# A change to a kernel

A Trainium2 kernel in raw Bass. Each change is traced through the code before it is run; then its result is given, and at the end why.

## The inputs

From the reference program:

~~~python
kernel_name = 'mk_seq_preln_d2_jaxref_r8_b31a83'
~~~

The reference program's inputs, by name, type and shape:

~~~text
L0_attn_x: float32 [16, 256, 128]
L0_attn_Wqkv: float32 [128, 384]
L0_attn_bqkv: float32 [384]
L0_attn_Wout: float32 [128, 128]
L0_attn_bout: float32 [128]
L0_ffn_wf: float32 [128, 128]
L0_ffn_uf: float32 [128, 128]
L0_ffn_bf: float32 [128]
L0_ffn_wi: float32 [128, 128]
L0_ffn_ui: float32 [128, 128]
L0_ffn_bi: float32 [128]
L0_ffn_wc: float32 [128, 128]
L0_ffn_uc: float32 [128, 128]
L0_ffn_bc: float32 [128]
L0_ffn_wo: float32 [128, 128]
L0_ffn_uo: float32 [128, 128]
L0_ffn_bo: float32 [128]
L0_ffn_in_c: float32 [128]
L1_attn_w_qkv: float32 [384, 128]
L1_attn_w_out: float32 [128, 128]
L1_ffn_Wr: float32 [128, 16]
L1_ffn_br: float32 [16]
L1_ffn_W1: float32 [16, 128, 256]
L1_ffn_b1: float32 [16, 256]
L1_ffn_W2: float32 [16, 256, 128]
L1_ffn_b2: float32 [16, 128]
~~~

## The kernel

This version passes the check below. Parts that the changes do not touch are left out, as marked.

~~~python
from contextlib import ExitStack
import concourse.bass as bass
from concourse import mybir
F32 = mybir.dt.float32
BF16 = mybir.dt.bfloat16
I32 = mybir.dt.int32
U32 = mybir.dt.uint32
ALU = mybir.AluOpType
ACT = mybir.ActivationFunctionType
AX = mybir.AxisListType
P = 128
B = 16
S = 256
D = 128
H = 16
HD = D // H
TT = S // P
EPS = 1e-5
NG = 4
RING = 3
PARTS = 3
PAIRS = PARTS * PARTS * HD
# ... lines 23 to 30 stand in the diff
class Signal:
    def __init__(self, nc, ctx, name, per=1):
        self.sem = ctx.enter_context(nc.semaphore(name))
        self.per = per
    def at(self, b, part=None):
        value = b * self.per + (self.per if part is None else part)
        assert not isinstance(value, int) or value > 0
        return value
    def due(self, b, part=None):
        value = b * self.per + (self.per if part is None else part)
        return not isinstance(value, int) or value > 0
def steady(eng, t):
    eng.nop(nofuse=True)
def newton_steps(t, pool, root, mark, b):
    y, u, v = root[:, 0, :], root[:, 1, :], root[:, 3, :]
    j = 0
    for _ in range(NEWTON):
# ... lines 48 to 53 left out
        steady(pool, t)
# ... lines 55 to 58 left out
def constants(pool, t, w):
# ... lines 60 to 79 left out
    for step, (op, base, sign) in enumerate(((ALU.is_ge, 0, 1), (ALU.is_ge, HD - 1, -1))):
        m = w["kv_mask"][:, 0:D].rearrange("p (h d) -> p h d", d=HD)
        pool.affine_select(out=m, in_=m, compare_op=op, fill=0.0, base=base, pattern=[[-HD * sign, H], [0, HD]],
                           channel_multiplier=sign).then_inc(t["consts"].sem, 1)
        pool.affine_select(out=w["kv_mask"][:, D:D + H], in_=w["kv_mask"][:, D:D + H], compare_op=op, fill=0.0, base=base,
                           pattern=[[-HD * sign, H]], channel_multiplier=sign).then_inc(t["consts"].sem, 1)
        pool.wait_ge(t["consts"].sem, 5 + 2 * step)
def attention_and_recurrence(nc, ctx, t, out_dbg=None):
    def sb(name, shape, dt=F32):
        return ctx.enter_context(nc.sbuf_tensor(name, shape, dt))
    def sig(name, per=1):
        return Signal(nc, ctx, name, per)
    with ExitStack() as scope:
        def psum(name, cols=512):
            return scope.enter_context(nc.psum_tensor(name, [P, cols], F32))
        def tmp(name, shape, dt=F32):
            return scope.enter_context(nc.sbuf_tensor(name, shape, dt))
        X, XN2T, state = t["X"], t["XN2T"], t["state"]
        ident, ident16 = t["ident"], t["ident16"]
        Wqkv, Wout = tmp("Wqkv", [P, 3 * D]), tmp("Wout", [P, D])
        Wqk = tmp("Wqk", [P, 2, D])
        bqk, bqk_s = tmp("bqk", [P, 2]), tmp("bqk_s", [P, 2])
# ... lines 102 to 105 left out
        stats1, mv1 = [tmp(f"stats1_{r}", [P, TT, 6]) for r in range(RING)], [tmp(f"mv1_{r}", [P, TT, 2]) for r in range(RING)]
        stats2, mv2 = [tmp(f"stats2_{r}", [P, TT, 6]) for r in range(RING)], [tmp(f"mv2_{r}", [P, TT, 2]) for r in range(RING)]
        root1, root2 = [tmp(f"root1_{r}", [P, 5, TT]) for r in range(RING)], [tmp(f"root2_{r}", [P, 5, TT]) for r in range(RING)]
        xn1 = [tmp(f"xn1_{r}", [P, TT, D]) for r in range(RING)]
        xn1T = [tmp(f"xn1T_{r}", [P, S]) for r in range(RING)]
        qk = [tmp(f"qk_{r}", [P, 2, S]) for r in range(RING)]
        part = tmp("part", [P, 2, PARTS, S], BF16)
        rest = tmp("rest", [P, 2, S])
        QS = [tmp(f"QS_{r}", [P, H, S], BF16) for r in range(RING)]
        KS = [tmp(f"KS_{r}", [P, H, S], BF16) for r in range(RING)]
        V = [tmp(f"V_{r}", [P, TT, H, 32]) for r in range(RING)]
        negmax = tmp("negmax", [P, TT, H])
# ... lines 118 to 124 stand in the diff
        onT = tmp("onT", [P, S])
        xb = [tmp(f"xb_{r}", [P, TT, D]) for r in range(RING)]
        xn2 = [tmp(f"xn2_{r}", [P, TT, D]) for r in range(RING)]
# ... lines 128 to 130 left out
        p_exp = [psum(f"p_exp{i}", 1024) for i in range(2)]
        p_max = [psum(f"p_max{i}") for i in range(2)]
        p_out = psum("p_out")
        p_misc = psum("p_misc")
        scratch = [nc.dram_tensor(f"scratch_{r}", [2, PARTS, HD, H * S], BF16).ap() for r in range(RING)]
        x_in = [sig(f"x_in{i}") for i in range(3)]
        w_in = sig("w_in", 16 * (8 + HD))
        consts = t["consts"]
        turned = sig("turned", 2)
        setup_done, ones_set = sig("setup_done", 5), sig("ones_set", 2)
        stats_a = sig("stats_a", 4)
        seed_a = sig("seed_a", 3)
        newton_a = sig("newton_a", 4 * NEWTON)
        norm_a = sig("norm_a", 2)
        xnT_p = sig("xnT_p")
        xnT_s = sig("xnT_s")
        qk_p = sig("qk_p")
        qk_s = sig("qk_s", 4)
        v_p = sig("v_p")
        v_s = sig("v_s")
        split = sig("split", 3)
        parts_out = sig("parts_out", 16)
        stack_in = sig("stack_in", 16 * (1 + PARTS))
        max_p = sig("max_p", 16)
        max_s = sig("max_s", 16)
        msplit = sig("msplit", 5)
        maxT_p = sig("maxT_p")
# ... lines 158 to 161 left out
        pv_p = sig("pv_p", 8)
# ... lines 163 to 181 left out
        gc_s = sig("gc_s")
# ... lines 183 to 195 left out
        def active(n, lag):
            return not isinstance(n, int) or 0 <= n - lag < B
        def at(n, first):
            return isinstance(n, int) and n == first
        block = scope.enter_context(nc.Block())
        @block.sync
        def _(sp):
# ... lines 203 to 210 stand in the diff
            sp.dma_start(Wout[:, :], t["Wout"]).then_inc(w_in.sem, 16)
            sp.dma_start(gates_w[:, :, :], t["gates_w"]).then_inc(w_in.sem, 16)
            sp.dma_start(gates_u[:, :, :], t["gates_u"]).then_inc(w_in.sem, 16)
            sp.dma_start(gates_b[:, :], t["gates_b"]).then_inc(w_in.sem, 16)
            sp.dma_start(c_start[:, :], t["in_c"]).then_inc(w_in.sem, 16)
            sp.dma_start(X[:, 4:2 * B, :], xv[:, 4:2 * B, :]).then_inc(x_in[2].sem, 16)
            def iteration(n, r):
                for step in range(5):
                    for dst, src in t["w2_loads"][2 * step:2 * step + 2] if at(n, step + 1) else []:
# ... lines 220 to 227 stand in the diff
                        .then_inc(parts_out.sem, 16)
                if active(n, 1):
                    b, q = n - 1, (r - 1) % RING
                    sp.wait_ge(maxT_s.sem, maxT_s.at(b))
                    sp.wait_ge(stack_in.sem, stack_in.at(b))
                    for i in range(PARTS):
                        sp.dma_start(QS[q][PADDED + i:PADDED + i + 1, :, :], maxT[i * H:(i + 1) * H, :])\
                            .then_inc(maxrow_in.sem, 16)
                if active(n, -1):
                    b, q = n + 1, (r + 1) % RING
                    sp.wait_ge(parts_out.sem, parts_out.at(b))
                    if isinstance(n, int) and b < RING:
# ... lines 240 to 245 stand in the diff
                        sp.dma_start(QS[q][k * ROWS_IN:(k + 1) * ROWS_IN, :, :], scratch[q][0].rearrange("m d c -> d m c")).then_inc(stack_in.sem, 16)
                steady(sp, t)
            pipeline(sp, iteration)
        @block.gpsimd
        def _(pool):
            constants(pool, t, t["w2"])
            def setup():
                pool.wait_ge(w_in.sem, w_in.at(0))
                pool.tensor_scalar(bqk_s[:, :], bqk[:, :], SCALE, None, ALU.mult).then_inc(setup_done.sem, 1)
                pool.memset(zeros[:, :], 0.0).then_inc(setup_done.sem, 1)
                pool.tensor_scalar(gates_uh[:, :, :], gates_u[:, :, :], 0.5, None, ALU.mult).then_inc(setup_done.sem, 1)
                pool.tensor_scalar(gates_bh[:, :], gates_b[:, :], 0.5, None, ALU.mult).then_inc(setup_done.sem, 1)
                pool.wait_ge(setup_done.sem, 4)
                pool.tensor_scalar(state[:, :], zeros[:, :], c_start[:, 0:1], 2.0, ALU.add, ALU.mult)\
                    .then_inc(setup_done.sem, 1)
            def layer_norm(b, mv, root, dst, nw, nm):
                wide = lambda m: m.rearrange("p (i o) -> p i o", o=1).broadcast_to([P, TT, D])
                pool.wait_ge(nw.sem, nw.at(b))
                steady(pool, t)
                pool.tensor_tensor(dst[:, :, :], X[:, bass.ds(2 * b, 2), :], wide(mv[:, :, 0]), ALU.subtract).then_inc(nm.sem, 1)
                pool.wait_ge(nm.sem, nm.at(b, 1))
# ... lines 267 to 280 stand in the diff
                    pool.wait_ge(qk_s.sem, qk_s.at(b))
                    if parts_out.due(b - 1):
                        pool.wait_ge(parts_out.sem, parts_out.at(b - 1))
                    pool.tensor_tensor(rest[:, :, :], qk[q][:, :, :], part[:, :, 0, :], ALU.subtract).then_inc(split.sem, 1)
                    pool.wait_ge(split.sem, split.at(b, 1))
                    steady(pool, t)
# ... lines 287 to 292 stand in the diff
                        pool.wait_ge(x1_s.sem, x1_s.at(b - RING))
                    steady(pool, t)
# ... lines 295 to 297 left out
                if active(n, 3):
                    b, q = n - 3, (r - 3) % RING
                    pool.wait_ge(seed_b.sem, seed_b.at(b))
                    newton(root2[q], newton_b, b)
                    if xn2T_p.due(b - RING):
                        pool.wait_ge(xn2T_p.sem, xn2T_p.at(b - RING))
                    layer_norm(b, mv2[q], root2[q], xn2[q], newton_b, norm_b)
            pipeline(pool, iteration)
        @block.vector
        def _(dve):
            for r in range(RING):
                dve.memset(V[r][:, :, :, :], 0.0).then_inc(t["v_set"].sem, 1)
            dve.wait_ge(t["v_set"].sem, 3)
            for r in range(RING):
                dve.memset(V[r][:, :, :, HD:HD + 1], 1.0).then_inc(t["v_set"].sem, 1)
            dve.wait_ge(t["v_set"].sem, 6)
            def layer_stats(b, stats, mv, root, st, sd, prev_norm):
                steady(dve, t)
# ... lines 316 to 319 left out
                for i in range(TT):
                    dve.wait_ge(st.sem, st.at(b, 1 + i))
                    steady(dve, t)
# ... lines 323 to 331 left out
            def row_max(b, u):
                i, hp = u // 8, u % 8
                dve.wait_ge(max_p.sem, max_p.at(b, u + 1))
                if u == 0:
                    if msplit.due(b - 1):
                        dve.wait_ge(msplit.sem, msplit.at(b - 1))
                dve.tensor_reduce(negmax[:, i, 2 * hp:2 * hp + 2], p_max[u % 2][:, :].rearrange("p (h k) -> p h k", h=2),
                                  AX.X, ALU.max, negate=True).then_inc(max_s.sem, 1)
            def split_max(b):
# ... lines 341 to 346 left out
                dve.tensor_tensor(maxrest[:, :, :], negmax[:, :, :], hs[0], ALU.subtract).then_inc(msplit.sem, 1)
# ... lines 348 to 350 left out
                dve.tensor_tensor(hs[2], maxrest[:, :, :], hs[1], ALU.subtract).then_inc(msplit.sem, 2)
            def step_cell(b):
# ... lines 353 to 357 left out
                dve.wait_ge(gc_s.sem, gc_s.at(b))
# ... lines 359 to 363 left out
            def quotient(b, i):
# ... lines 365 to 367 left out
                heads = p_misc[:, :].rearrange("p (h c) -> p h c", c=32)
                dve.reciprocal(rz[:, i, :], heads[:, :, HD]).then_inc(rz_s.sem, 1)
                dve.wait_ge(rz_s.sem, rz_s.at(b, i + 1))
                dve.tensor_tensor(on[:, i, :].rearrange("p (h d) -> p h d", d=HD), heads[:, :, 0:HD],
                                  rz[:, i, :].rearrange("p (h o) -> p h o", o=1).broadcast_to([P, H, HD]), ALU.mult)\
                    .then_inc(on_s.sem, 1)
            def iteration(n, r):
# ... lines 375 to 408 stand in the diff
                        dve.wait_ge(x1_s.sem, x1_s.at(b))
                        layer_stats(b, stats2[q], mv2[q], root2[q], stats_b, seed_b, norm_b)
                    if s == 3 and active(n, 3):
                        quotient(n - 3, 1)
                    if s == 0 and active(n, 5):
                        step_cell(n - 5)
# ... lines 415 to 423 stand in the diff
                               ACT.Copy).then_inc(turned.sem, 1)
            def iteration(n, r):
                for s in range(8):
                    if s == 0 and active(n, -1):
                        b, q = n + 1, (r + 1) % RING
                        act.wait_ge(xnT_p.sem, xnT_p.at(b))
                        if v_p.due(b - RING):
                            act.wait_ge(v_p.sem, v_p.at(b - RING))
                        act.activation(xn1T[q][:, :], p_misc[:, 0:S], ACT.Copy).then_inc(xnT_s.sem, 1)
                    if s == 1 and active(n, -1):
                        b, q = n + 1, (r + 1) % RING
                        act.wait_ge(qk_p.sem, qk_p.at(b))
                        if parts_out.due(b - 1):
                            act.wait_ge(parts_out.sem, parts_out.at(b - 1))
                        if split.due(b - 1):
                            act.wait_ge(split.sem, split.at(b - 1))
                        if at(b, 0):
                            act.wait_ge(setup_done.sem, 1)
                        for j, sc in enumerate((SCALE, 1.0)):
                            for dst in (qk[q][:, j, :], part[:, j, 0, :]):
                                act.activation(dst, p_misc[:, j * S:(j + 1) * S], ACT.Identity,
                                               bias=(bqk_s if j == 0 else bqk)[:, j:j + 1], scale=sc).then_inc(qk_s.sem, 1)
                    if s == 4 and active(n, 3):
                        b = n - 3
                        act.wait_ge(onT_p.sem, onT_p.at(b))
                        if proj_p.due(b - 1):
                            act.wait_ge(proj_p.sem, proj_p.at(b - 1))
                        act.activation(onT[:, :], p_misc[:, 0:S], ACT.Copy).then_inc(onT_s.sem, 1)
                    if s == 5 and active(n, 4):
# ... lines 453 to 456 left out
                        act.activation(xn2T[:, :], p_misc[:, 0:S], ACT.Copy).then_inc(xn2T_s.sem, 1)
                        act.activation(XN2T[:, b, :], p_misc[:, 0:S], ACT.Copy).then_inc(xn2T_k.sem, 1)
                    if s == 6 and active(n, 1):
# ... lines 460 to 463 left out
                        act.activation(maxT[:, :], p_misc[0:PARTS * H, 0:S // 2].bitcast(BF16), ACT.Copy).then_inc(maxT_s.sem, 1)
                    if s == 7 and active(n, 4):
# ... lines 466 to 469 left out
                        for j in range(2):
                            act.activation(gate[:, j, :], p_misc[:, j * S:(j + 1) * S], ACT.Tanh, bias=gates_bh[:, j:j + 1], scale=0.5)\
                                .then_inc(gfi_s.sem, 1)
                    if active(n, 2):
# ... lines 474 to 482 stand in the diff
                    if s == 0 and active(n, 3):
                        copy_out(n - 3, r, 3)
                    if s == 7 and active(n, 4):
                        b = n - 4
                        act.wait_ge(gc_p.sem, gc_p.at(b))
                        act.activation(gate[:, 2, :], p_misc[:, 0:S], ACT.Tanh, bias=gates_b[:, 2:3]).then_inc(gc_s.sem, 1)
            def copy_out(b, q, g):
                act.wait_ge(pv_p.sem, pv_p.at(b, 2 * g + 2))
# ... lines 491 to 493 left out
                act.activation(OT[q][:, g, :], p_out[:, 0:S], ACT.Copy).then_inc(OT_s.sem, 1)
            pipeline(act, iteration)
        @block.tensor
        def _(pe):
            def scores(b, q, s):
                g, kt = s // 2, s % 2
                if prob_s.due(b, s - 1):
                    pe.wait_ge(prob_s.sem, prob_s.at(b, s - 1))
                for j in range(4):
                    h = 4 * g + j
                    mm = pe.matmul(p_exp[s % 2][:, j * S:(j + 1) * S], KS[q][:, h, kt * P:(kt + 1) * P], QS[q][:, h, :],
                                   start=True, stop=True)
                mm.then_inc(score_p.sem, 1)
            def weigh(b, q, s):
                g, kt = s // 2, s % 2
                if prob_s.due(b, s + 1):
                    pe.wait_ge(prob_s.sem, prob_s.at(b, s + 1))
                if s == 0:
                    pe.wait_ge(v_s.sem, v_s.at(b))
                if kt == 0:
# ... lines 514 to 520 stand in the diff
                i, hp = u // 8, u % 8
                if max_s.due(b, u - 1):
                    pe.wait_ge(max_s.sem, max_s.at(b, u - 1))
                for j in range(2):
                    h = 2 * hp + j
                    mm = pe.matmul(p_max[u % 2][:, j * S:(j + 1) * S], QS[q][0:PADDED, h, i * P:(i + 1) * P], KS[q][0:PADDED, h, :],
                                   start=True, stop=True)
                mm.then_inc(max_p.sem, 1)
            def turn(src, n_tiles=TT):
                for i in range(n_tiles):
                    mm = pe.transpose(p_misc[:, i * P:(i + 1) * P], src[:, i, :], ident[:, :])
                return mm
            def misc(n, r, at_slot):
                b3, b4, q3, q4 = n - 3, n - 4, (r - 3) % RING, (r - 4) % RING
                if at_slot == "0" and active(n, -1):
                    c, qc = n + 1, (r + 1) % RING
                    pe.wait_ge(norm_a.sem, norm_a.at(c))
                    if active(n, 5):
# ... lines 539 to 546 stand in the diff
                if at_slot == "1" and active(n, -1):
                    c, qc = n + 1, (r + 1) % RING
                    pe.wait_ge(xnT_s.sem, xnT_s.at(c))
                    if at(c, 0):
                        pe.wait_ge(turned.sem, turned.at(0))
                    for j in range(2):
# ... lines 553 to 564 stand in the diff
                    if i:
# ... lines 566 to 573 stand in the diff
                    for g in range(NG):
                        mm = pe.transpose(p_misc[:, g * P:(g + 1) * P], OT[q3][:, g, i * P:(i + 1) * P], ident[:, :])
                    mm.then_inc(OQ_p.sem, 1)
# ... lines 577 to 579 left out
                if at_slot == "4b" and active(n, 3):
                    pe.wait_ge(onT_s.sem, onT_s.at(b3))
                    for i in range(TT):
                        mm = pe.matmul(p_misc[:, i * P:(i + 1) * P], onT[:, i * P:(i + 1) * P], Wout[:, :], start=True, stop=True)
                    mm.then_inc(proj_p.sem, 1)
                if at_slot == "5" and active(n, 4):
# ... lines 586 to 588 left out
                    else:
                        if gc_s.due(n - 5):
                            pe.wait_ge(gc_s.sem, gc_s.at(n - 5))
                    turn(xn2[q4]).then_inc(xn2T_p.sem, 1)
                if at_slot == "6" and active(n, 1):
                    if msplit.due(n - 1):
                        pe.wait_ge(msplit.sem, msplit.at(n - 1))
                    if active(n, 4):
                        pe.wait_ge(xn2T_s.sem, xn2T_s.at(b4))
                        pe.wait_ge(xn2T_k.sem, xn2T_k.at(b4))
# ... lines 599 to 605 stand in the diff
                                          maxpart[:, i, :, :].rearrange("p k h -> p (k h)"), ident16[:, :])
                    mm.then_inc(maxT_p.sem, 1)
                if at_slot == "6b" and active(n, 4):
# ... lines 609 to 614 left out
                    for j in range(2):
                        pe.matmul(p_misc[:, j * S:(j + 1) * S], gates_w[:, j, :], xn2T[:, :], start=True, stop=False)
                        mm = pe.matmul(p_misc[:, j * S:(j + 1) * S], gates_uh[:, j, :], state[:, :], start=False, stop=True)
                    mm.then_inc(gfi_p.sem, 1)
                if at_slot == "7b" and active(n, 4):
                    pe.wait_ge(gfi_s.sem, gfi_s.at(b4))
                    pe.matmul(p_misc[:, 0:S], gates_w[:, 2, :], xn2T[:, :], start=True, stop=False)
                    pe.matmul(p_misc[:, 0:S], gates_uh[:, 2, :], state[:, :], start=False, stop=True).then_inc(gc_p.sem, 1)
            def iteration(n, r):
                q1, q2 = (r - 1) % RING, (r - 2) % RING
                if at(n, -1):
                    pe.wait_ge(w_in.sem, w_in.at(0))
                    pe.wait_ge(consts.sem, t["n_consts"])
                if at(n, 1):
# ... lines 629 to 641 stand in the diff
                            if maxrow_in.due(n - 2):
                                pe.wait_ge(maxrow_in.sem, maxrow_in.at(n - 2))
                        scores(n - 2, q2, s)
# ... lines 645 to 654 stand in the diff
HID = 256
TOP = 2
TOKENS = B * S
# ... lines 658 to 667 left out
def linear_attention_and_routing(nc, ctx, t):
    def sig(name, per=1):
        return Signal(nc, ctx, name, per)
    with ExitStack() as scope:
        def psum(name, cols=512):
            return scope.enter_context(nc.psum_tensor(name, [P, cols], F32))
        def tmp(name, shape, dt=F32):
            return scope.enter_context(nc.sbuf_tensor(name, shape, dt))
# ... lines 676 to 681 left out
        KVones = [tmp(f"KVones_{r}", [P, TT, D + H]) for r in range(PAIR)]
# ... lines 683 to 692 left out
        KVm = tmp("KVm", [P, D + H])
        qfT = tmp("qfT", [P, S])
        den, on3, on3T = tmp("den", [P, TT, H]), tmp("on3", [P, TT, D]), tmp("on3T", [P, S])
# ... lines 696 to 731 left out
        def active(n, lag):
            return not isinstance(n, int) or 0 <= n - lag < B
        def at(n, first):
            return isinstance(n, int) and n == first
# ... lines 736 to 743 left out
        def plan_tiles(dve):
# ... lines 745 to 754 left out
            then(dve.tensor_tensor(full[:, :], count[:, :], w["region"][:, :], ALU.subtract))
# ... lines 756 to 766 left out
            then(dve.tensor_tensor(prevt[:, :], w["iota_t"][:, 0:1], prevt[:, :], ALU.subtract))
# ... lines 768 to 789 left out
        def _(sp):
# ... lines 791 to 793 left out
            for dst, src in t["w3_loads"]:
                sp.dma_start(dst[tuple(slice(None) for _ in dst.shape)], src).then_inc(w["loaded3"].sem, 16)
# ... lines 796 to 802 left out
        def _(pool):
# ... lines 804 to 810 left out
            for r in range(PAIR):
                pool.memset(KVones[r][:, :, D:D + H], 1.0).then_inc(s2.sem, 1)
# ... lines 813 to 818 left out
            pool.tensor_tensor(brest[:, :], w["b_all"][:, :], bparts[:, 0, :], ALU.subtract).then_inc(bsplit.sem, 1)
# ... lines 820 to 822 left out
            pool.tensor_tensor(brest[:, :], brest[:, :], bparts[:, 1, :], ALU.subtract).then_inc(bsplit.sem, 1)
            pool.wait_ge(bsplit.sem, bsplit.at(0, 5))
            pool.tensor_copy(bparts[:, 2, :], brest[:, :]).then_inc(bsplit.sem, 1)
            def iteration(n, r):
                o = 1 - r
                if active(n, 5):
# ... lines 829 to 836 left out
                    steady(pool, t)
# ... lines 838 to 841 left out
                if active(n, 4) and not (isinstance(n, int) and n - 4 < PAIR):
                    b = n - 4
                    pool.wait_ge(sent.sem, sent.at(b - PAIR))
                    steady(pool, t)
                    pool.tensor_scalar(pay[r][:, :, :, D + 1].bitcast(I32), pay[r][:, :, :, D + 1].bitcast(I32), float(PAIR * TOP * TT), None, ALU.add)\
                        .then_inc(ids_up.sem, 1)
                if active(n, 4):
                    b = n - 4
                    pool.wait_ge(nm4.sem, nm4.at(b))
                    steady(pool, t)
# ... lines 852 to 861 left out
        def _(dve):
            def root_step(m, r, step):
# ... lines 864 to 866 left out
                newton = step - 3
# ... lines 868 to 877 left out
                elif step == 1:
                    dve.wait_ge(sd.sem, sd.at(m, 1))
                    dve.tensor_scalar(u.bitcast(U32), v.bitcast(U32), 1, None, ALU.logical_shift_right).then_inc(sd.sem, 1)
                elif step == 2:
                    dve.wait_ge(sd.sem, sd.at(m, 2))
                    dve.tensor_scalar(y.bitcast(I32), u.bitcast(I32), -1.0, float(MAGIC), ALU.mult, ALU.add).then_inc(sd.sem, 1)
                elif newton < 3 * NEWTON:
                    if newton:
                        dve.wait_ge(nw.sem, nw.at(m, newton))
                    else:
                        dve.wait_ge(sd.sem, sd.at(m))
                    if newton % 3 == 0:
                        dve.tensor_tensor(u, y, y, ALU.mult).then_inc(nw.sem, 1)
                    elif newton % 3 == 1:
# ... lines 892 to 899 left out
            def iteration(n, r):
# ... lines 901 to 946 left out
                if active(n, 0):
                    dve.wait_ge(x2_s.sem, x2_s.at(n))
                    steady(dve, t)
                    for i in range(TT):
                        dve.bn_stats(stats3[r][:, i, :], X[:, 2 * n + i, :]).then_inc(st3.sem, 1)
                if active(n, 3):
                    b = n - 3
                    dve.wait_ge(x3_s.sem, x3_s.at(b))
                    steady(dve, t)
                    for i in range(TT):
                        dve.bn_stats(stats4[o][:, i, :], X[:, 2 * b + i, :]).then_inc(st4.sem, 1)
                if active(n, 0):
# ... lines 959 to 961 left out
                    steady(dve, t)
                    for i in range(TT):
                        dve.bn_aggr(mv[r][:, i, :], stats3[r][:, i, :]).then_inc(st3.sem, 1)
                if active(n, 3):
# ... lines 966 to 969 left out
                    steady(dve, t)
# ... lines 971 to 991 left out
                if active(n, 1):
                    qkp = p_qkv[:, :].rearrange("p (i c) -> p i c", i=TT)[:, :, 0:2 * D]
                    halves = [x.rearrange("p i (g a d) -> p i g a d", a=2, d=HD // 2) for x in (qkp, t2[:, :, :], w["sinf"][:, :, :])]
# ... lines 995 to 1011 left out
                if active(n, 2):
# ... lines 1013 to 1016 left out
                    dve.tensor_tensor(KVm[:, :], p_kvo[:, 0:D + H], w["kv_mask"][:, :], ALU.mult).then_inc(kv_s.sem, 1)
# ... lines 1018 to 1048 left out
                if active(n, 2):
# ... lines 1050 to 1053 left out
                    dve.tensor_scalar(den[:, :, :], outs[:, :, D:D + H], 1e-6, None, ALU.max).then_inc(o_s.sem, 1)
# ... lines 1055 to 1072 left out
                if active(n, 2):
                    b = n - 2
                    dve.wait_ge(o_s.sem, o_s.at(b, 2))
                    dve.tensor_tensor(on3[:, :, :].rearrange("p i (h d) -> p i h d", d=HD), outs[:, :, 0:D].rearrange("p i (h d) -> p i h d", d=HD),
                                      wide(den[:, :, :].rearrange("p i (h o) -> p i h o", o=1), [P, TT, H, HD]), ALU.mult).then_inc(o_s.sem, 1)
# ... lines 1078 to 1095 left out
        def _(act):
            act.wait_ge(uc_ready.sem, 1)
            act.activation(UC[:, :], p_u[:, 0:S], ACT.Identity, bias=w["bo"][:, 0:1]).then_inc(uc_ready.sem, 1)
            def iteration(n, r):
                o = 1 - r
                if active(n, 1):
# ... lines 1102 to 1106 left out
                    for i in range(TT):
                        act.activation(xn3[o][:, i, :], X[:, 2 * b + i, :], ACT.Identity, bias=root[o][:, 2, i:i + 1],
                                       scale=root[o][:, 0, i:i + 1]).then_inc(nm3.sem, 1)
# ... lines 1110 to 1126 left out
                if active(n, 2):
# ... lines 1128 to 1131 left out
                    act.activation(ex[:, :, :], rot[r][:, :, :], ACT.Exp).then_inc(el_s.sem, 1)
                    act.activation(rl[:, :, :], rot[r][:, :, :], ACT.Relu).then_inc(el_s.sem, 1)
                if active(n, 4):
# ... lines 1135 to 1140 left out
                    for i in range(TT):
                        act.activation(pay[r][:, :, i, 0:D], X[:, bass.ds(2 * b + i, 1), :].broadcast_to([P, TOP, D]), ACT.Identity,
                                       bias=root[o][:, 2, TT + i:TT + i + 1], scale=root[o][:, 0, TT + i:TT + i + 1]).then_inc(nm4.sem, 1)
# ... lines 1144 to 1175 left out
        def _(pe):
# ... lines 1177 to 1183 left out
            def turn(dst, src):
                for i in range(TT):
                    mm = pe.transpose(dst[:, i * P:(i + 1) * P], src[:, i, 0:P], ident[:, :])
                return mm
            def iteration(n, r):
# ... lines 1189 to 1205 left out
                if active(n, 3):
# ... lines 1207 to 1210 left out
                    for i in range(TT):
                        mm = pe.matmul(p_u[:, i * P:(i + 1) * P], on3T[:, i * P:(i + 1) * P], w["Wout2"][:, :], start=True, stop=True)
                    mm.then_inc(u_p.sem, 1)
# ... lines 1214 to 1231 left out
                if active(n, 4):
# ... lines 1233 to 1236 left out
                    for i in range(TT):
                        pe.matmul(p_r[:, i * E:(i + 1) * E], xn4T[:, i * P:(i + 1) * P], w["Wr"][:, :], start=True, stop=False)
                        mm = pe.matmul(p_r[:, i * E:(i + 1) * E], w["one_row"][:, :], w["br"][:, :], start=False, stop=True)
                    mm.then_inc(lg_p.sem, 1)
                if active(n, 2):
# ... lines 1242 to 1246 left out
                    for i in range(TT):
                        mm = pe.matmul(p_kvo[:, 0:D + H], feat[r][:, i, D:2 * D], KVones[r][:, i, :], start=(i == 0), stop=(i == 1))
                    mm.then_inc(kv_p.sem, 1)
# ... lines 1250 to 1257 left out
                if active(n, 2):
# ... lines 1259 to 1261 left out
                    for i in range(TT):
                        mm = pe.matmul(p_kvo[:, i * S:i * S + D + H], qfT[:, i * P:(i + 1) * P], KVm[:, :], start=True, stop=True)
                    mm.then_inc(o_p.sem, 1)
# ... lines 1265 to 1281 left out
def experts(nc, ctx, t):
    def sig(name, per=1):
        return Signal(nc, ctx, name, per)
    with ExitStack() as scope:
        def psum(name, cols=512):
            return scope.enter_context(nc.psum_tensor(name, [P, cols], F32))
        def tmp(name, shape, dt=F32):
            return scope.enter_context(nc.sbuf_tensor(name, shape, dt))
        w, X, ident, disp, back = t["w2"], t["X"], t["ident"], t["disp"], t["back"]
# ... lines 1291 to 1416 left out
        def _(pe):
# ... lines 1418 to 1420 left out
            def step(i, k, r):
                if i is not None:
# ... lines 1423 to 1425 left out
                    for h in range(2):
                        mm = pe.transpose(p_x[r % 2][:, h * P:(h + 1) * P], rows[r][:, h, 0:D], ident[:, :])
                    mm.then_inc(x_p.sem, 1)
                for j, q, _ in behind(i, k, r, 1):
# ... lines 1430 to 1434 left out
                    for h in range(2):
                        for c in range(2):
                            dst = p_hid[q % 2][:, (2 * h + c) * P:(2 * h + c + 1) * P]
                            pe.matmul(dst, w["bp"][:, bass.ds(es[h], 1), c * P:(c + 1) * P].rearrange("p o c -> p (o c)"), w["ones16"][:, :],
                                      start=True, stop=False)
                            mm = pe.matmul(dst, w1[q][:, h, c * P:(c + 1) * P], xT[q][:, h * P:(h + 1) * P], start=False, stop=True)
                    mm.then_inc(hid_p.sem, 1)
                for j, q, _ in behind(i, k, r, 2):
# ... lines 1443 to 1446 left out
                    for h in range(2):
                        dst = p_y[q % 2][:, h * D:(h + 1) * D]
# ... lines 1449 to 1453 left out
                    mm.then_inc(y_p.sem, 1)
            pipeline(pe, step)
def program(nc, x, Wqkv, bqk, bv, Wout, bout, gates_w, gates_u, gates_b, in_c, wo, uo, bo, Wqkv2, Wout2, Wr, br, W1, W2, b2, cosf, sinf, out):
    with ExitStack() as ctx:
# ... lines 1458 to 1463 left out
        t["disp"] = nc.dram_tensor("disp", [E * REGION + P, ROW], F32).ap()
        t["back"] = nc.dram_tensor("back", [TOP * TOKENS, D], F32).ap()
# ... lines 1466 to 1469 left out
                           before=sb("before", [P, P], BF16), ones16=sb("ones16", [P, P], BF16), iota_e=sb("iota_e", [P, E]),
# ... lines 1471 to 1480 left out
        w.update(W1=sb("W1", [P, E, HID + 2]), W2=sb("W2", [P, E, 2, D]), bp=sb("bp", [P, E, HID + D], BF16), b_all=sb("b_all", [E, HID + D]),
                 fill=sb("fill", [P, ROW]))
# ... lines 1483 to 1524 left out
~~~

## The check

Each version is built for the chip and then run in the instruction-level simulator with its race detector on. The run must end, and the outputs must be finite and agree with the reference within bounds. A version can fail by a data race, a semaphore race, a deadlock, NaN or inf, wrong values, a read of memory that it has not written, or a refusal by the build. The simulator fills memory that was never written with NaN and refuses most reads of bytes that still belong to an earlier tile.

## Change 1, to the kernel above

~~~diff
--- before.py
+++ after.py
@@ -23,8 +23,7 @@
 ROWS_IN = PARTS * HD
 PADDED = 96
 SCALE = HD ** -0.5
-MAX_BEFORE = range(3)
-MAX_AT = [range(a, b) for a, b in ((3, 5), (5, 7), (7, 9), (9, 11), (11, 14), (14, 16), (16, 16), (16, 16))]
+MAX_AT = [range(2 * ((s + 4) % 8), 2 * ((s + 4) % 8) + 2) for s in range(8)]
 MAGIC = 0x5F3759DF
 NEWTON = 3
 TWO_ONES = 1.0 + 0x3F80 / 2 ** 23
@@ -118,7 +117,7 @@
         maxrest = tmp("maxrest", [P, TT, H])
         maxpart = tmp("maxpart", [P, TT, PARTS, H], BF16)
         maxT = tmp("maxT", [PARTS * H, S], BF16)
-        probs = [tmp(f"probs_{r}", [P, 4, S]) for r in range(2)]
+        probs = [tmp(f"probs_{r}", [P, 4, S]) for r in range(4)]
         OT = [tmp(f"OT_{r}", [P, NG, S]) for r in range(RING)]
         rz = tmp("rz", [P, TT, H])
         on = tmp("on", [P, TT, D])
@@ -203,8 +202,6 @@
             xv = t["x_dram"].rearrange("(n p) d -> p n d", p=P)
             sp.dma_start(X[:, 0:2, :], xv[:, 0:2, :]).then_inc(x_in[0].sem, 16)
             sp.dma_start(Wqkv[:, :], t["Wqkv"]).then_inc(w_in.sem, 16)
-            for d in range(HD):
-                sp.dma_start(bqk[d * H:(d + 1) * H, :], t["bqk"].rearrange("(h d) j -> d h j", d=HD)[d]).then_inc(w_in.sem, 16)
             sp.dma_start(bv[:, :], t["bv"].partition_broadcast(P)).then_inc(w_in.sem, 16)
             sp.dma_start(bo[:, :], t["bout"].partition_broadcast(P)).then_inc(w_in.sem, 16)
             sp.dma_start(X[:, 2:4, :], xv[:, 2:4, :]).then_inc(x_in[1].sem, 16)
@@ -220,8 +217,6 @@
                         sp.dma_start(dst[tuple(slice(None) for _ in dst.shape)], src).then_inc(t["w2"]["loaded"].sem, 16)
                 if active(n, -1):
                     b, q = n + 1, (r + 1) % RING
-                    if stack_in.due(b - 1):
-                        sp.wait_ge(stack_in.sem, stack_in.at(b - 1))
                     sp.wait_ge(qk_s.sem, qk_s.at(b))
                     sp.wait_ge(split.sem, split.at(b))
                     sp.dma_start(scratch[q].rearrange("j i d (h t) -> (d h) (j i) t", t=S), part[:, :, :, :].rearrange("p j i t -> p (j i) t"))\
@@ -240,6 +235,8 @@
                         sp.wait_ge(ones_set.sem, ones_set.at(b))
                     if score_p.due(b - RING):
                         sp.wait_ge(score_p.sem, score_p.at(b - RING))
+                    if stack_in.due(b - 1):
+                        sp.wait_ge(stack_in.sem, stack_in.at(b - 1))
                     keys = scratch[q][1].rearrange("k (d o) c -> (k d) o c", o=1)
                     sp.dma_start(KS[q][0:PAIRS, :, :], keys.broadcast_to([ROWS_IN, PARTS, H * S])).then_inc(stack_in.sem, 16)
                     for k in range(PARTS):
@@ -267,14 +264,7 @@
                 pool.tensor_tensor(dst[:, :, :], dst[:, :, :], wide(root[:, 0, :]), ALU.mult).then_inc(nm.sem, 1)
             newton = lambda root, mark, b: newton_steps(t, pool, root, mark, b)
             def iteration(n, r):
-                if active(n, -2):
-                    pool.wait_ge(seed_a.sem, seed_a.at(n + 2))
-                    q = (r + 2) % RING
-                    newton(root1[q], newton_a, n + 2)
-                    if xnT_p.due(n + 2 - RING):
-                        pool.wait_ge(xnT_p.sem, xnT_p.at(n + 2 - RING))
-                    layer_norm(n + 2, mv1[q], root1[q], xn1[q], newton_a, norm_a)
-                if at(n, -2):
+                if at(n, -1):
                     setup()
                 if active(n, -1):
                     b, q = n + 1, (r + 1) % RING
@@ -287,6 +277,13 @@
                     pool.tensor_copy(part[:, :, 1, :], rest[:, :, :]).then_inc(split.sem, 1)
                     pool.wait_ge(split.sem, split.at(b, 2))
                     pool.tensor_tensor(part[:, :, 2, :], rest[:, :, :], part[:, :, 1, :], ALU.subtract).then_inc(split.sem, 1)
+                if active(n, -2):
+                    pool.wait_ge(seed_a.sem, seed_a.at(n + 2))
+                    q = (r + 2) % RING
+                    newton(root1[q], newton_a, n + 2)
+                    if xnT_p.due(n + 2 - RING):
+                        pool.wait_ge(xnT_p.sem, xnT_p.at(n + 2 - RING))
+                    layer_norm(n + 2, mv1[q], root1[q], xn1[q], newton_a, norm_a)
                 if active(n, 2):
                     b, q = n - 2, (r - 2) % RING
                     if x1_s.due(b - RING):
@@ -375,34 +372,27 @@
                 for i in range(3):
                     if at(n, i - 2):
                         dve.wait_ge(x_in[i].sem, 16)
-                for q in range(RING):
-                    if at(n, q - 2):
-                        dve.memset(QS[q][64:, :, :].bitcast(F32), 0.0).then_inc(ones_set.sem, 1)
-                        dve.memset(KS[q][64:, :, :].bitcast(F32), TWO_ONES).then_inc(ones_set.sem, 1)
                 for s in range(8):
-                    units = [lambda u=u: row_max(n - 1, u) for u in MAX_AT[s]] if active(n, 1) else []
-                    if s == 7 and active(n, 0):
-                        units = [lambda u=u: row_max(n, u) for u in MAX_BEFORE]
-                    units += [lambda: None] * (3 - len(units))
+                    lag = 1 if s < 4 else 0
+                    units = [lambda u=u: row_max(n - lag, u) for u in MAX_AT[s]] if active(n, lag) else [lambda: None] * 2
                     units[0]()
                     if s == 2 and active(n, 0):
                         dve.wait_ge(v_p.sem, v_p.at(n))
                         if pv_p.due(n - RING):
                             dve.wait_ge(pv_p.sem, pv_p.at(n - RING))
-                        dve.tensor_tensor(V[r][:, :, :, 0:HD], p_misc[:, 0:S].rearrange("p (i h d) -> p i h d", i=TT, d=HD),
+                        dve.tensor_tensor(V[r][:, :, :, 0:HD], p_out[:, S:2 * S].rearrange("p (i h d) -> p i h d", i=TT, d=HD),
                                           bv[:, :].rearrange("p (o h d) -> p o h d", o=1, d=HD).broadcast_to([P, TT, H, HD]), ALU.add)\
                             .then_inc(v_s.sem, 1)
                     if s == 3 and active(n, 3):
                         quotient(n - 3, 0)
                     units[1]()
-                    units[2]()
                     if s == 4 and active(n, 3):
                         b, q = n - 3, (r - 3) % RING
                         dve.wait_ge(proj_p.sem, proj_p.at(b))
                         dve.wait_ge(xb_s.sem, xb_s.at(b))
                         dve.tensor_tensor(X[:, bass.ds(2 * b, 2), :], p_misc[:, 0:S].rearrange("p (i d) -> p i d", i=TT), xb[q][:, :, :], ALU.add)\
                             .then_inc(x1_s.sem, 1)
-                    if s == 5 and active(n, 1):
+                    if s == 3 and active(n, 1):
                         split_max(n - 1)
                     if s == 5 and active(n, 3):
                         b, q = n - 3, (r - 3) % RING
@@ -415,9 +405,15 @@
                     if s == 1 and active(n, -2):
                         q = (r + 2) % RING
                         layer_stats(n + 2, stats1[q], mv1[q], root1[q], stats_a, seed_a, norm_a)
+                    for q in range(RING):
+                        if s == 1 and at(n, q - 2):
+                            dve.memset(QS[q][64:, :, :].bitcast(F32), 0.0).then_inc(ones_set.sem, 1)
+                            dve.memset(KS[q][64:, :, :].bitcast(F32), TWO_ONES).then_inc(ones_set.sem, 1)
             pipeline(dve, iteration)
         @block.scalar
         def _(act):
+            for d in range(HD):
+                act.dma_start(bqk[d * H:(d + 1) * H, :], t["bqk"].rearrange("(h d) j -> d h j", d=HD)[d]).then_inc(w_in.sem, 16)
             act.wait_ge(w_in.sem, w_in.at(0))
             for j in range(2):
                 act.activation(Wqk[:, j, :].rearrange("p (d h) -> p d h", h=H), Wqkv[:, j * D:(j + 1) * D].rearrange("p (h d) -> p d h", d=HD),
@@ -474,9 +470,9 @@
                         b = n - 2
                         if score_p.due(b, s + 1):
                             act.wait_ge(score_p.sem, score_p.at(b, s + 1))
-                        if pv_p.due(b, s - 1):
-                            act.wait_ge(pv_p.sem, pv_p.at(b, s - 1))
-                        act.activation(probs[s % 2][:, :, :].rearrange("p j q -> p (j q)"), p_exp[s % 2][:, :], ACT.Exp)\
+                        if pv_p.due(b, s - 3):
+                            act.wait_ge(pv_p.sem, pv_p.at(b, s - 3))
+                        act.activation(probs[s % 4][:, :, :].rearrange("p j q -> p (j q)"), p_exp[s % 2][:, :], ACT.Exp)\
                             .then_inc(prob_s.sem, 1)
                         if s % 2 == 0 and s > 0:
                             copy_out(n - 2, (r - 2) % RING, s // 2 - 1)
@@ -514,7 +510,7 @@
                     if OT_s.due(b, g):
                         pe.wait_ge(OT_s.sem, OT_s.at(b, g))
                 for j in range(4):
-                    mm = pe.matmul(p_out[32 * j:32 * j + 32, 0:S], V[q][:, kt, 4 * g + j, :], probs[s % 2][:, j, :],
+                    mm = pe.matmul(p_out[32 * j:32 * j + 32, 0:S], V[q][:, kt, 4 * g + j, :], probs[s % 4][:, j, :],
                                    start=(kt == 0), stop=(kt == 1))
                 mm.then_inc(pv_p.sem, 1)
             def maxima(b, q, u):
@@ -539,8 +535,6 @@
                         pe.wait_ge(gc_s.sem, gc_s.at(n - 5))
                     elif active(n, 2):
                         pe.wait_ge(maxT_s.sem, maxT_s.at(n - 2))
-                    elif active(n, 1):
-                        pe.wait_ge(v_s.sem, v_s.at(n - 1))
                     elif active(n, 0):
                         pe.wait_ge(qk_s.sem, qk_s.at(n))
                     turn(xn1[qc]).then_inc(xnT_p.sem, 1)
@@ -553,12 +547,10 @@
                         mm = pe.matmul(p_misc[:, j * S:(j + 1) * S], Wqk[:, j, :], xn1T[qc][:, :], start=True, stop=True)
                     mm.then_inc(qk_p.sem, 1)
                 if at_slot == "2" and active(n, 0):
-                    if active(n, -1):
-                        pe.wait_ge(qk_s.sem, qk_s.at(n + 1))
-                    else:
-                        pe.wait_ge(gc_s.sem, gc_s.at(n - 5))
-                    for i in range(TT):
-                        mm = pe.matmul(p_misc[:, i * P:(i + 1) * P], xn1T[r][:, i * P:(i + 1) * P], Wqkv[:, 2 * D:3 * D], start=True, stop=True)
+                    if v_s.due(n - 1):
+                        pe.wait_ge(v_s.sem, v_s.at(n - 1))
+                    for i in range(TT):
+                        mm = pe.matmul(p_out[:, S + i * P:S + (i + 1) * P], xn1T[r][:, i * P:(i + 1) * P], Wqkv[:, 2 * D:3 * D], start=True, stop=True)
                     mm.then_inc(v_p.sem, 1)
                 if at_slot in ("3", "3b") and active(n, 3):
                     i = ("3", "3b").index(at_slot)
@@ -566,8 +558,8 @@
                         pe.wait_ge(on_s.sem, on_s.at(b3, 1))
                     else:
                         pe.wait_ge(OT_s.sem, OT_s.at(b3))
-                        if active(n, 0):
-                            pe.wait_ge(v_s.sem, v_s.at(n))
+                        if active(n, -1):
+                            pe.wait_ge(qk_s.sem, qk_s.at(n + 1))
                         elif active(n, 5):
                             if gc_s.due(n - 5):
                                 pe.wait_ge(gc_s.sem, gc_s.at(n - 5))
@@ -599,7 +591,7 @@
                     elif active(n, 3):
                         pe.wait_ge(x1_s.sem, x1_s.at(b3))
                     else:
-                        pe.wait_ge(v_s.sem, v_s.at(n))
+                        pe.wait_ge(qk_s.sem, qk_s.at(n + 1))
                     steady(pe, t)
                     for i in range(TT):
                         mm = pe.transpose(p_misc[0:PARTS * H, i * P // 2:(i + 1) * P // 2].bitcast(BF16),
@@ -629,13 +621,12 @@
                     pe.wait_ge(setup_done.sem, 5)
                     pe.wait_ge(t["v_set"].sem, 6)
                 for s in range(8):
-                    units = [lambda u=u: maxima(n - 1, q1, u) for u in MAX_AT[s]] if active(n, 1) else []
-                    if s == 7 and active(n, 0):
+                    lag, qm = (1, q1) if s < 4 else (0, r)
+                    units = [lambda u=u: maxima(n - lag, qm, u) for u in MAX_AT[s]] if active(n, lag) else [lambda: None] * 2
+                    if s == 4 and active(n, 0):
                         pe.wait_ge(stack_in.sem, stack_in.at(n))
                         if isinstance(n, int) and n < RING:
                             pe.wait_ge(ones_set.sem, ones_set.at(n))
-                        units = [lambda u=u: maxima(n, r, u) for u in MAX_BEFORE]
-                    units += [lambda: None] * (3 - len(units))
                     units[0]()
                     if active(n, 2):
                         if s == 0:
@@ -645,10 +636,11 @@
                     misc(n, r, str(s))
                     units[1]()
                     if s == 0 and active(n, 3):
-                        weigh(n - 3, r, 7)
-                    if s and active(n, 2):
-                        weigh(n - 2, q2, s - 1)
-                    units[2]()
+                        for back in (6, 7):
+                            weigh(n - 3, r, back)
+                    if s and s % 2 == 0 and active(n, 2):
+                        for back in (s - 2, s - 1):
+                            weigh(n - 2, q2, back)
                     misc(n, r, str(s) + "b")
             pipeline(pe, iteration)
 E = 16
~~~

### Trace

1. Hunks in order.
 - `MAX_AT`: units 8..15 in slots 0..3, units 0..7 in slots 4..7; `MAX_BEFORE` goes.
 - `probs`: 2 buffers become 4.
 - Sync drops the 16 `bqk` loads, and `stack_in.at(b - 1)` moves below the write of `scratch`.
 - Pool: `setup()` moves to n=-1, and newton/layer_norm for n+2 moves behind the split.
 - DVE: the QS/KS memsets go to the end of slot 1, the lag changes, V is read from `p_out[:, S:2*S]`, `split_max` goes to slot 3.
 - ACT: issues the `bqk` loads; exp waits `pv_p.at(b, s - 3)` and writes `probs[s % 4]`.
 - PE: V goes to `p_out[:, S:...]` behind `v_s.at(n - 1)` only; the `p_misc` waits in misc 0, 3 and 6 change; the maxima lag changes; weighs run in pairs.

2. Row maxima. Slot 4 gives range(0,2), slot 7 (6,8), slot 0 (8,10), slot 3 (14,16): 16 units per batch, on PE and DVE alike. At n=16 slots 0..3 finish batch 15, and slots 4..7 are idle. Could unit 0 of batch n overwrite `negmax` too soon? DVE issues `split_max(n - 1)` in slot 3, and unit 0 waits `msplit.at(n-1)` in slot 4. For `p_max`, PE unit 0 waits 16n-1, so unit 14 of the previous batch has been read. Closed.

3. `probs`. exp s overwrites what weigh s-4 read. For s=4, `pv_p.at(b,1)` means weigh 0 is done. For s=0, 8b-3 means weigh 4 of b-1 is done, issued in PE slot 6. For s=3, 8b means all eight. exp 3 needs weigh 7 from PE slot 0, which needs only exp 7 of the earlier batch. exp 6 needs weigh 2 (slot 4), which needs exp 2 and 3 and `OT_s.at(b,1)`. `copy_out` 0 follows exp 2 on ACT and needs weighs 0 and 1, issued in slot 2 after exps 0 and 1. No cycle appears. Growth is 2*4*256*4 = 8 KiB per partition. The total cannot be formed, since the allocation lines and the place of `w.update` among the calls are partly omitted.

4. Loads and sync. `w_in` expects 16*(8+16). Sync issues Wqkv, bv, bo, Wout, gates_w, gates_u, gates_b and c_start, which is 8, and ACT issues 16. All visible waits take the full total. Can `scratch[q]` be overwritten while batch b-3 is still being read? Iteration n-1 already waited `stack_in.at(b-2)` before its own loads, so those reads have landed. Batch b's increments on `stack_in` begin after `stack_in.at(b-1)`, so the counts stay unambiguous. Closed.

5. Pool and memsets. At n=-2 Pool normalises batch 0. At n=-1 it runs setup, splits batch 0, then normalises batch 1. ACT's wait for `setup_done` 1 is met before Pool needs `qk_s`. The q=0 memsets run at n=-2, q=1 at -1, q=2 at 0; sync waits `ones_set.at(b)` at n=b-1 and PE at n=b. All are issued in time.

6. `p_misc` ownership. In misc 0, n=0 and n=1 wait `qk_s.at(n)`, the last user of the preceding iteration; n=2 waits `maxT_s.at(0)`, right for the transpose at n=1. Misc 3 at n=3..14 waits `qk_s.at(n+1)`; n=15 waits `gc_s.at(10)`. Misc 6 at n=1,2 waits `qk_s.at(n+1)`. These close.

7. Accumulation in `p_out`. V uses `start=True` in the bank where the PV groups accumulate. The Trainium skill's PSUM page says that such a matmul clears the written bits of the whole 2 KiB bank over the quadrants it touches. Could it fall between kt=0 and kt=1? Pairs are issued back to back (0,1 in slot 2 and so on), and misc 2 is issued before that slot's pair. No group is open, so the sums survive.

8. Bank ownership of `p_out`: it has 512 fp32 columns, one bank. Its accessors are now PE (weigh at 0:256, V at 256:512), ACT (`copy_out`) and DVE (the V add). Is V's write ordered after ACT's last `copy_out`? Take n=3. PE slot 0 issues weighs 6 and 7 of batch 0, and ACT slot 0 runs exp 0 of batch 1, then `copy_out(0, r, 3)`. PE's waits up to misc 2 include `xnT_s.at(4)` (ACT, before exp 0), `prob_s.at(1,1)` for scores 2 (exp 0, also before the copy), max_s from DVE, and `v_s.at(2)`. The removed `qk_s.at(n+1)` came from ACT slot 1, after that copy. None of the remaining waits covers OT_s for group 3. V(3) may write the bank while ACT reads it.

9. Is the DVE read of V ordered before the next weigh? Take n=2, slot 2. PE writes V(2) into `p_out[:, 256:512]` and increments `v_p`. DVE then reads all 128 partitions of it. PE goes on to maxima unit 13 of batch 1, which waits max_s for units up to 11 only; DVE does those before the V add. Then `weigh(0, q2, 0)` waits `prob_s.at(0,1)`, `v_s.at(0)` and, where due, `OT_s.at(0,0)`. The next wait on V(2) is `v_s.at(n - 1)` in iteration 3. So `p_out[32*j:32*j+32, 0:S]` is written in all four quadrants, with nothing ordering it against DVE's read.

10. Do disjoint columns save it? The PSUM page states that a TensorE write with a VectorE or ScalarE access in one bank and quadrant collides even at disjoint columns, and asks for guarding by bank and quadrant. The columns differ, but the bank and quadrants do not. The pair in step 9 repeats for n=2..15, with only a two-matmul unit between V and the weigh, against a DVE read of 256 elements per partition. Overlap is therefore probable, and an ordering is absent on every schedule.

11. Weighing. Steps 2 to 7 leave slot counts, ring reuse, `p_misc` and accumulation sound. Steps 8 and 9 each leave an unordered cross-engine pair in the `p_out` bank; the DVE read against `weigh` is met first, at n=2, and the ACT copy against V at n=3. Values could well stay right if only bytes are compared, so the remaining doubt is whether the detector works per bank. The forecast is a data race, by bank conflict on `p_out`.

Verdict before the run: it fails with a data race (chance of passing: 24 in 100).

### Result

The version failed with a data race.

~~~text
PsumBankConflict: PSUM bank conflict (core 0): DVE READ(p_out) and the earlier PE WRITE(p_out) both use PSUM bank 6, partitions 0-31, and nothing orders them: the earlier instruction is PE instruction #97 and engine DVE is only synchronized with PE instructions through #94.
Prior Instruction I-4470 :  PE Matmult wait:S[v_s]>=1 out=[dt.float32@p_out_set:[[512, 32], [1, 256]]] in=[dt.float32@probs_0_set:[[1024, 128], [1, 256]], dt.float32@V_0_set:[[1024, 128], [1, 32]]] start_tensor_calc=True stop_tensor_calc=False tile_size=(128, 32) tile_position=(0, 0) 
Current Instruction I-1878 : DVE TensorTensor wait:S[v_p]>=3 out=[dt.float32@V_2_set:[[1024, 128], [32, 32], [1, 8]]] in=[dt.float32@p_out_set+256:[[512, 128], [1, 256]], dt.float32@bv_set:[[128, 128], [0, 2], [1, 128]]] op=AluOpType.add  update:S[v_s]++1
~~~

## Trying a fix

Step 9 found this: PE #97, kt=0 of weigh 0 at n=2, writes p_out columns 0:256 while DVE, synchronized through #94, reads V(2) behind v_p>=3. PE needs v_s.at(n) before that weigh. Step 8's copy_out pair needs OT_s.at(n - 3) before V.

~~~diff
--- before.py
+++ after.py
@@ -548,4 +548,6 @@
                     mm.then_inc(qk_p.sem, 1)
                 if at_slot == "2" and active(n, 0):
+                    if OT_s.due(n - 3):
+                        pe.wait_ge(OT_s.sem, OT_s.at(n - 3))
                     if v_s.due(n - 1):
                         pe.wait_ge(v_s.sem, v_s.at(n - 1))
@@ -639,4 +641,6 @@
                         for back in (6, 7):
                             weigh(n - 3, r, back)
+                    if s == 2 and active(n, 0) and active(n, 2):
+                        pe.wait_ge(v_s.sem, v_s.at(n))
                     if s and s % 2 == 0 and active(n, 2):
                         for back in (s - 2, s - 1):
~~~

The bank now passes in turn from copy_out 3 on ACT to V on PE, to the V add on DVE, and back to weigh 0; copy_out 0 follows weigh 1, so the two readers are ordered too. The new waits need only ACT slot 0 and the DVE add in slot 2, whose predecessors PE has already issued, so no cycle appears. The per-batch count of OT_s is likely 4. Moved p_misc waits or omitted lines could still hide a second fault. Chance of passing: 83 in 100.

The patched version passed the check.

The run confirms that both waits together pass; neither was tested alone, and the patched version was not run on a chip. The `v_s` wait cures the reported pair. The `OT_s` wait answers step 8's pair, which no message reported. V stays in `p_out`, but in iterations that compute V after n=1, weigh 0 no longer overlaps the DVE add. That `OT_s` counts 4 per batch is a guess at a left-out line.

## Why change 1 failed

The PSUM page's rule decides: accesses of two engines are kept apart by bank and quadrant, not by column, so each handover of `p_out` from one engine to another in the same quadrants must be ordered. Before the change V was written to and read from `p_misc`, another bank, and only PE and ACT met in `p_out`. A chip could be harmed: by that page, overlapping accesses of this kind raise `PSUM_COLLISION`, and colliding reads mostly get wrong data. Not run on a chip.

The trace in hindsight. The forecast was right, and step 9 decided it. Steps 7 and 10 hold as well.

False steps:
- Step 1: "the 16 `bqk` loads". The loop is `range(HD)` with HD = 128 // 16 = 8.
- Step 4: "16*(8+16)" and "ACT issues 16". The total is 16 * (8 + 8) = 256, met by 8 sync and 8 ACT loads.
- Step 3: weigh 2 "needs exp 2 and 3". It waits for `prob_s.at(b, 3)`, which is exps 0 to 2.

Step 3 left the space total open; the version ran in the simulator, so space is settled. Step 11's doubt whether the detector works per bank is settled too. Step 8's second pair was not reported, since the run stopped at the first; the patched version orders it, so no run shows whether it would have failed alone.

To carry over. When a matmul result moves into unused columns of a PSUM tensor that other engines use, list every PE, ACT and DVE access to that bank and find what orders each cross-engine pair that shares a 32-partition quadrant. Disjoint columns do not separate such a pair.
